# A change to a kernel

A Trainium2 kernel in raw Bass. Each change is traced through the code before it is run; then its result is given, and at the end why.

## The inputs

From the reference program:

~~~python
kernel_name = 'mk_gnn_preln_d1_gnn_r32_5e6e5a'
_drawn_inputs = setup_inputs
def setup_inputs(seed: int=0):
    np.random.seed(seed)
    _w = jnp.asarray
    def _rec_inputs():
        import jax
        import jax.numpy as jnp
        _gk = jax.random.key(seed)
        x = -0.0003713 + 1 * jax.random.normal(jax.random.fold_in(_gk, 1), (50000, 256), jnp.float32)
        src = jax.random.randint(jax.random.fold_in(_gk, 2), (25000,), 0, 50000, jnp.int32)
        dst = jnp.minimum((50000 * jax.random.uniform(jax.random.fold_in(_gk, 3), (25000,)) ** 2.0).astype(jnp.int32), 49999)
        _o = jnp.argsort(dst, stable=True)
        src = src[_o]
        dst = dst[_o]
        edge_attr_256 = -6.47781e-05 + 0.999943 * jax.random.normal(jax.random.fold_in(_gk, 12), (25000, 256), jnp.float32)
        return (x, src, dst, edge_attr_256)
    x, src, dst, edge_attr_256 = _rec_inputs()
    def _L0_gnn_setup():
        import jax, jax.numpy as jnp
        import numpy as np
        N_NODES = 50000
        N_EDGES = 25000
        DIM2 = 256
        N_TYPES = 256
        N_HEADS = 4
        TEMP = 1.0
        key = jax.random.key(seed)
        ks = jax.random.split(key, 8)
        src_embedding = jax.random.normal(ks[0], (N_NODES, DIM2), jnp.float32)
        edge_embedding = jax.random.normal(ks[1], (N_EDGES, DIM2), jnp.float32)
        src_idx = jax.random.randint(ks[2], (N_EDGES,), 0, N_NODES)
        dst_idx = jax.random.randint(ks[3], (N_EDGES,), 0, N_NODES)
        W_fc = jax.random.normal(ks[4], (N_TYPES, DIM2), jnp.float32) / np.sqrt(DIM2)
        b_fc = jnp.zeros((N_TYPES,), jnp.float32)
        Q = jax.random.normal(ks[5], (N_HEADS, N_TYPES), jnp.float32) / np.sqrt(N_TYPES)
        Wg = jax.random.normal(ks[6], (N_HEADS, N_TYPES), jnp.float32) / np.sqrt(N_TYPES)
        bg = jnp.zeros((N_HEADS,), jnp.float32)
        return {'src_embedding': src_embedding, 'edge_embedding': edge_embedding, 'W_fc': W_fc, 'b_fc': b_fc, 'Q': Q, 'Wg': Wg, 'bg': bg, 'src_idx': src_idx, 'dst_idx': dst_idx}
    _L0_gnn_all = _L0_gnn_setup()
    _L0_gnn_in = {k: v for k, v in _L0_gnn_all.items() if k in ('W_fc', 'b_fc', 'Q', 'Wg', 'bg')}
    del _L0_gnn_all
    return {'x': x, 'src': src, 'dst': dst, 'edge_attr_256': edge_attr_256, 'L0_gnn_W_fc': _L0_gnn_in['W_fc'], 'L0_gnn_b_fc': _L0_gnn_in['b_fc'], 'L0_gnn_Q': _L0_gnn_in['Q'], 'L0_gnn_Wg': _L0_gnn_in['Wg'], 'L0_gnn_bg': _L0_gnn_in['bg']}
def setup_inputs(seed=0):
    import zlib
    import numpy as np
    out = dict(_drawn_inputs(seed))
    spreads = {'L0_gnn_b_fc': (0.0, 0.737), 'L0_gnn_bg': (0.0, 0.8)}
    factors = {'L0_gnn_Q': 6.237, 'L0_gnn_Wg': 8.0}
    for name, (base, spread) in spreads.items():
        noise = np.random.default_rng([zlib.crc32(name.encode()), seed]).standard_normal(out[name].shape)
        drawn = base * np.exp(spread * noise) if base else spread * noise
        out[name] = jnp.asarray(drawn.astype(out[name].dtype))
    for name, factor in factors.items():
        out[name] = (out[name] * factor).astype(out[name].dtype)
    return out
~~~

## The kernel

This version passes the check below. Parts that the changes do not touch are left out, as marked.

~~~python
from contextlib import ExitStack
import concourse.bass as bass
from concourse import mybir
F32 = mybir.dt.float32
I32 = mybir.dt.int32
ALU = mybir.AluOpType
ACT = mybir.ActivationFunctionType
AX = mybir.AxisListType
P = 128
BIG = 1.0e30
LN_EPS = 1e-5
BODY = 16
ADD_LAG, TURN_LAG, RELU_LAG, MUL_LAG, OUT_LAG = 1, 2, 3, 4, 6
def gnn_layer(nc, x, src, dst, edge_attr, w_fc, b_fc, q_w, g_w, b_g, out):
    N, D = x.shape
    E = src.shape[0]
    T = w_fc.shape[0]
    H = q_w.shape[0]
    K = 2 * H
    C = 2 * H + 1
    KD, KT = D // P, T // P
    TILES = -(-E // P)
    LAST = E - (TILES - 1) * P
    BLK = -(-TILES // P)
    TP = BLK * P
    NODES = -(-N // P)
    NP1 = NODES + 1
    PAD = 1 << 16
    SHIFT = P.bit_length() - 1
    NT = T + K
    RING = 124
    QUADS = -(-TILES // 4)
    STAGE = 8
    SPILL = TILES - RING - STAGE
    BEHIND = 12
    AHEAD_OF_PE = 36
    FIRST = 8
    TAIL = 16
    PARTS, PART = 4, 147
    COLS = PARTS * PART
    COUNT_ROW = 96
    TURNS_IN = (0, 1, 6)
    assert RING % 4 == 0 and SPILL % STAGE == 0 and SPILL <= RING and TILES % 4 == 0
    LN_GROUPS = ([(t, 1) for t in (0, 1)] + [(t, 2) for t in (2, 4, 6)] + [(t, 4) for t in range(8, TILES - 8, 4)]
                 + [(t, 2) for t in range(TILES - 8, TILES - 2, 2)] + [(t, 1) for t in (TILES - 2, TILES - 1)])
    LN_GROUP_OF = [g for g, (t0, n) in enumerate(LN_GROUPS) for _ in range(n)]
    MEASURED_IN = ([-3, -2, -1, -1, 0, 1, 2, 3, 4, 4, 5, 5] + [t - 6 for t in range(12, TILES - 8)]
                   + [TILES - 12, TILES - 11] + [t - 4 for t in range(TILES - 6, TILES - 2)]
                   + [t - 3 for t in (TILES - 2, TILES - 1)])
    COLLECTED_IN = [MEASURED_IN[t0 + n - 1] for t0, n in LN_GROUPS]
    assert len(LN_GROUP_OF) == len(MEASURED_IN) == TILES and MEASURED_IN == sorted(MEASURED_IN)
    assert all(c + 2 < t0 + 1 for c, (t0, n) in zip(COLLECTED_IN, LN_GROUPS))
    GROUP = 4
    GROUPS = -(-NODES // GROUP)
    STEPS = TILES + NODES - 1
    AHEAD = 12
    HALF = AHEAD // 2
    TURNS = STEPS // AHEAD
    NEEDS = STEPS // HALF
    WORDS = 2 * HALF
    HALVES = -(-STEPS // HALF)
    THREES = -(-(N // (GROUP * P)) // 3)
    POS = 12
    SLOTS = POS // 4
    assert STEPS % HALF and HALF % 3 == 0 and STEPS + AHEAD < 1024 and GROUPS < 128 and POS <= 16
    assert all((j * 683) >> 13 == j // POS for j in range(NODES))
    assert COLS == HALVES * HALF and TILES - P <= COUNT_ROW and THREES * 3 <= P
    FULL = N // (GROUP * P)
    assert GROUPS == FULL + 1 and FULL % 2 == 1
    LAST_WHOLE = (N - FULL * GROUP * P) // P
    XS, YS = 4, 4
    PERIOD = 12
    ROUNDS = FULL // PERIOD
    BY_POOL = (0,)
    assert FULL % 4 == 1 and (FULL - 1) % 4 in BY_POOL
    assert PERIOD % SLOTS == 0 and PERIOD % XS == 0 and LAST_WHOLE == 2 and N % P and FULL % PERIOD == 1
    scratch = nc.dram_tensor("p_spill", [SPILL // 4 * P, 4 * T], F32).ap()
    words_out = nc.dram_tensor("words", [P, 16], I32).ap()
    with ExitStack() as ctx:
        def sb(name, shape, dt=F32):
            return ctx.enter_context(nc.sbuf_tensor(name, shape, dt))
        def sem(name):
            return ctx.enter_context(nc.semaphore(name))
        bank = ctx.enter_context(nc.psum_tensor("bank", [P, 8, 512], F32))
        p_keep = sb("p_keep", [P, RING + STAGE, T])
        arena = sb("arena", [P, 10240])
        logits = sb("logits", [P, TP, K])
        w_all = sb("w_all", [P, KD, NT])
        bias = sb("bias", [P, NT])
        ident = sb("ident", [P, P])
        ones = sb("ones", [P, P])
        step_tile = sb("step_tile", [P, STEPS])
        rel = sb("rel", [P, STEPS])
        wgt = sb("wgt", [P, STEPS])
        dst_f = sb("dst_f", [P, BLK, P])
        idx = sb("idx", [P, TP], I32)
        spread = sb("spread", [P, AHEAD, P])
        zero = sb("zero", [P, 1])
        stats = sb("stats", [P, BODY, 6])
# ... lines 100 to 102 left out
        eps = sb("eps", [P, 1])
        bg_b = sb("bg_b", [P, H])
        column = sb("column", [P, P], I32)
        tab = sb("tab", [P, 48])
# ... lines 107 to 123 left out
        RW = BLK * P
# ... lines 125 to 128 left out
        def small(base, o, *dims):
            n = 1
            for d in dims:
                n *= d
            flat_ = base[:, o:o + n]
            names = "abcd"[:len(dims)]
            if len(dims) > 1:
                flat_ = flat_.rearrange("p (" + " ".join(names) + ") -> p " + " ".join(names),
                                        **{k: d for k, d in zip(names[1:], dims[1:])})
            return flat_, o + n
# ... lines 139 to 187 left out
        after = tail[:, o:o + BLK * COLS].rearrange("p (b s) -> p b s", b=BLK); o += BLK * COLS
# ... lines 189 to 207 left out
        step_of = tab[:, o:o + BLK]; o += BLK
        assert o <= 48
        o = 16
        words = tab_i[:, 0:16]
# ... lines 212 to 215 left out
        low_i, high_i = tab_i[0:THREES, o:o + 1], tab_i[0:THREES, o + 1:o + 2]; o += 2
        assert o <= 48
        pads_set = sem("pads_set")
        tile_0_in = sem("tile_0_in")
# ... lines 220 to 223 left out
        w_turned, qg_turned, q_t_ready = sem("w_turned"), sem("qg_turned"), sem("q_t_ready")
        wq_done, w_ready = sem("wq_done"), sem("w_ready")
        table_step, table_summed, rows_copied = sem("table_step"), sem("table_summed"), sem("rows_copied")
        words_stored, words_in = sem("words_stored"), sem("words_in")
        dve_step, pool_step = sem("dve_step"), sem("pool_step")
        node_step = sem("node_step")
        sums_ready, mean_ready, selected = sem("sums_ready"), sem("mean_ready"), sem("selected")
        gain_ready, by_first_done = sem("gain_ready"), sem("by_first_done")
        gathered = [sem(f"gathered{k}") for k in range(BODY)]
        ea_in = [sem(f"ea_in{k}") for k in range(4)]
        stats_done, mv_done = sem("stats_done"), sem("mv_done")
        std_done, rstd_done, norm_ready = sem("std_done"), sem("rstd_done"), sem("norm_ready")
        ln_done, added, turned, relu_done = sem("ln_done"), sem("added"), sem("turned"), sem("relu_done")
        multiplied, p_out, padded = sem("multiplied"), sem("p_out"), sem("padded")
        spilled = [sem("spilled0"), sem("spilled1")]
        next_in = sem("next_in")
        rows_turned, rows_read = sem("rows_turned"), sem("rows_read")
        keep_turned, keep_set = sem("keep_turned"), sem("keep_set")
        ends_ready, ends_turned = sem("ends_ready"), sem("ends_turned")
        chain_ready, chain_turned = sem("chain_ready"), sem("chain_turned")
        diff_ready, exp_done = sem("diff_ready"), sem("exp_done")
        c_ready, wgt_summed, wgt_ready = sem("c_ready"), sem("wgt_summed"), sem("wgt_ready")
        spread_ready, stepped = sem("spread_ready"), sem("stepped")
        p_ready, zeroed = sem("p_ready"), sem("zeroed")
        reloaded = [sem("reloaded0"), sem("reloaded1")]
        sig_done, summed, last_summed = sem("sig_done"), sem("summed"), sem("last_summed")
        x_in = [sem(f"x_in{k}") for k in range(XS)]
        x_pool = [sem(f"x_pool{k}") for k in range(XS)]
        stored = [sem(f"stored{k}") for k in range(YS)]
        def rows_of(t):
            return LAST if t == TILES - 1 else P
        def x_row(t):
            return p_keep[0:rows_of(t), t, :] if t < RING else xg[0:rows_of(t), t % BODY, :]
        bound_by_shape = "the slot is below RING + STAGE and the place below POS by how the table is made"
        block = ctx.enter_context(nc.Block())
        @block.sync
        def _(sp):
            for half in range(2):
                sp.sem_inc(spilled[half], 16)
            ea_rows = edge_attr[0:(TILES - 1) * P, :].rearrange("(t p) d -> p t d", p=P)
            def load_ea(quad):
                if quad >= 4:
                    sp.wait_ge(added, 4 * quad - BODY + 4)
                to = ea[:, 4 * (quad % 4):4 * (quad % 4) + 4, :]
                if quad < QUADS - 1:
                    sp.dma_start(to, ea_rows[:, 4 * quad:4 * quad + 4, :]).then_inc(ea_in[quad % 4], 16)
                else:
                    sp.dma_start(to[:, 0:3, :], ea_rows[:, 4 * quad:4 * quad + 3, :]).then_inc(ea_in[quad % 4], 16)
                    sp.dma_start(to[0:LAST, 3, :], edge_attr[(TILES - 1) * P:E, :]).then_inc(ea_in[quad % 4], 16)
            def spill(n4):
                half = (n4 // 4) % 2
                sp.wait_ge(p_out, (RING + n4 + 4) // 2)
                sp.dma_start(scratch[n4 // 4 * P:(n4 // 4 + 1) * P, :],
                             p_keep[:, RING + 4 * half:RING + 4 * half + 4, :].rearrange("p t d -> p (t d)")
                             ).then_inc(spilled[half], 16)
            whole = (TILES - 1) * P
            def load_tiles(tile, dram, e0, done_):
                n = (whole - e0) // P - P
                sp.dma_start(tile[:, 0, :], dram[e0:e0 + P * P].rearrange("(t e) -> t e", e=P)).then_inc(done_, 16)
                sp.dma_start(tile[0:n, 1, :], dram[e0 + P * P:whole].rearrange("(t e) -> t e", e=P)).then_inc(done_, 16)
                sp.dma_start(tile[n:n + 1, 1, 0:LAST], dram[whole:E].rearrange("(t e) -> t e", t=1)).then_inc(done_, 16)
            with nc.allow_non_contiguous_dma(reason="the indices of the first tiles, turned, once"):
                sp.dma_start(idx[:, 0:1], src[0:P].rearrange("(t e) -> e t", e=P)).then_inc(tile_0_in, 16)
# ... lines 287 to 327 left out
            for half in range(2):
                sp.wait_ge(spilled[half], 16 + 16 * len(range(half, SPILL // 4, 2)))
            sp.wait_ge(words_in, 64)
            sp.wait_ge(c_ready, 1)
            sp.sem_inc(p_ready, RING)
            def reload(quad, half):
                steps = sp.value_load(free_of[:, bass.ds(4 * quad + 3, 1)], min_val=AHEAD + 1, max_val=STEPS + AHEAD)
                sp.wait_ge(stepped, steps)
                sp.dma_start(p_keep[:, bass.ds(4 * quad, 4), :].rearrange("p t d -> p (t d)"),
                             scratch[bass.ds(quad * P, P), :]).then_inc(reloaded[half], 16)
# ... lines 338 to 351 left out
        def _(pool):
# ... lines 353 to 363 left out
            pool.iota(count_i, pattern=[[1, COLS]], base=0, channel_multiplier=0).then_inc(const_set, 1)
            pool.memset(logits[:, TILES - 1:TP, :], 0.0).then_inc(const_set, 1)
            pool.wait_ge(tile_0_in, 16)
            for t in range(TILES):
# ... lines 368 to 376 left out
                if t >= AHEAD_OF_PE:
                    pool.wait_ge(multiplied, t - AHEAD_OF_PE + 1)
                if t >= RING + BODY:
                    pool.wait_ge(ln_done, t - BODY + 1)
# ... lines 381 to 405 left out
            def add_four(g0, first, more):
                for slot in range(4):
                    pool.wait_ge(sig_done, g0 + slot + 1)
                    if first or slot not in BY_POOL:
                        pool.wait_ge(x_in[slot], g0 * 4 + 16)
                    else:
                        pool.wait_ge(x_pool[slot], g0 * 4)
                    pool.tensor_tensor(yout[:, slot, :, :], yout[:, slot, :, :], xin[:, slot, :, :],
                                       ALU.add).then_inc(summed, 1)
                    if slot in more:
                        pool.wait_ge(summed, g0 + slot + 1)
                        pool.dma_start(xin[:, slot, :, :], x_later[:, bass.ds((g0 + slot + XS) * GROUP, GROUP), :]
                                       ).then_inc(x_pool[slot], 16)
            add_four(0, True, BY_POOL)
            with pool.Fori(1, FULL // 4 - 1) as four:
                add_four(four * 4, False, BY_POOL)
            add_four(FULL - FULL % 4 - 4, False, [k for k in BY_POOL if FULL - FULL % 4 + k < FULL])
        @block.scalar
        def _(act):
            def normalize(t):
                m, n = t % BODY, rows_of(t)
                act.wait_ge(norm_ready, LN_GROUP_OF[t] + 1)
                if t >= 4:
                    act.wait_ge(turned, t - 4 + 1)
                nc.scalar.activation(u[0:n, t % 4, :], x_row(t), ACT.Relu, bias=negmr[0:n, m:m + 1],
                                     scale=rstd[0:n, m:m + 1]).then_inc(ln_done, 1)
            def relu(t):
                n = rows_of(t)
                act.wait_ge(turned, t + 1)
                if t >= 4:
                    act.wait_ge(multiplied, t - 4 + 1)
                nc.scalar.activation(msg_t[:, t % 4, :, 0:n],
                                     bank[:, TURNS_IN[t % len(TURNS_IN)], 0:D].rearrange("p (c e) -> p c e", c=KD)[:, :, 0:n],
                                     ACT.Relu).then_inc(relu_done, 1)
            def root(g):
                (t, n), m = LN_GROUPS[g], LN_GROUPS[g][0] % BODY
                act.wait_ge(mv_done, t + n)
                nc.scalar.activation(rstd[:, m:m + n], mv[:, m:m + n, 1], ACT.Sqrt, bias=eps[:, 0:1]).then_inc(std_done, 1)
            act.dma_start(w_nat, w_fc.rearrange("(c p) d -> p c d", p=P)).then_inc(w_in, 16)
            act.dma_start(qg[0:H, :], q_w).then_inc(w_in, 16)
            act.dma_start(qg[H:K, :], g_w).then_inc(w_in, 16)
            with nc.allow_non_contiguous_dma(reason="one column of biases, once"):
                act.dma_start(b_col, b_fc.rearrange("(c p) -> p c", p=P)).then_inc(b_in, 16)
            act.dma_start(bias[:, 0:T], b_fc.rearrange("(a n) -> a n", a=1).broadcast_to([P, T])).then_inc(b_in, 16)
            act.dma_start(bg_b[:, :], b_g.rearrange("(a n) -> a n", a=1).broadcast_to([P, H])).then_inc(b_in, 16)
            def copy_rows(to, n):
                act.wait_ge(table_summed, n + 2)
                nc.scalar.activation(to, bank[:, 7, 0:to.shape[1]], ACT.Copy).then_inc(rows_copied, 1)
            act.wait_ge(const_set, 10)
            for k in range(MEASURED_IN[0], TILES + RELU_LAG):
                if 0 <= k < TILES:
                    normalize(k)
                if 0 <= k - RELU_LAG:
                    relu(k - RELU_LAG)
                for g in range(len(LN_GROUPS)):
                    if COLLECTED_IN[g] == k - 1:
                        root(g)
                if k == 34:
                    copy_rows(rel[:, 0:PART], 0)
                elif k == 38:
                    copy_rows(rel[:, PART:2 * PART], 1)
                elif k == 42:
                    copy_rows(rel[:, 2 * PART:3 * PART], 2)
                elif k == 46:
# ... lines 470 to 475 left out
            def load_x(g, slot):
                act.dma_start(xin[:, slot, :, :], x_rows[:, bass.ds(g * GROUP, GROUP), :]).then_inc(x_in[slot], 16)
# ... lines 478 to 481 left out
            turned_keep = bank[0:C, 5, :].rearrange("p (s t) -> p s t", s=2)
            nc.scalar.activation(keep_row, turned_keep, ACT.Copy).then_inc(keep_set, 1)
            nc.scalar.activation(keep_neg, turned_keep, ACT.Copy, scale=BIG, bias=-BIG).then_inc(keep_set, 1)
            act.wait_ge(diff_ready, 1)
            nc.scalar.activation(w_run, w_run, ACT.Exp).then_inc(exp_done, 1)
# ... lines 487 to 492 left out
            def clear(z):
                nc.scalar.activation(bank[:, 2 * z:2 * z + 2, :], zero[:, 0:1].unsqueeze(2).broadcast_to([P, 2, 512]),
                                     ACT.Copy).then_inc(zeroed, 1)
            nc.scalar.activation(eps[:, 0:1], zero[:, 0:1], ACT.Sigmoid)
            act.wait_ge(rows_read, 1)
# ... lines 498 to 503 left out
            def load_last_x():
                slot = FULL % XS
                act.dma_start(xin[:, slot, 0:LAST_WHOLE, :],
                              x[FULL * GROUP * P:last_row, :].rearrange("(t p) d -> p t d", p=P)
                              ).then_inc(x_in[slot], 16)
                act.dma_start(xin[0:N % P, slot, LAST_WHOLE, :], x[last_row:N, :]).then_inc(x_in[slot], 16)
            def places(z, n):
                return bank[:, 2 * z:2 * z + 2, :].rearrange("p b (h t) -> p (b h) t", h=2)[:, 0:n, :]
            def sigmoid(g, k, steps):
                act.wait_ge(stepped, steps)
                nc.scalar.activation(yout[:, k % YS, :, :], places(k % SLOTS, GROUP), ACT.Sigmoid).then_inc(sig_done, 1)
            def steps_of(three):
                word = act.value_load(done_of[:, bass.ds(three, 1)], min_val=0, max_val=(1 << 30) - 1)
                return word & 1023, (word >> 10) & 1023, word >> 20
            def store(g, slot):
                act.wait_ge(summed, g + 1)
                act.dma_start(o_rows[:, bass.ds(g * GROUP, GROUP), :], yout[:, slot, :, :]).then_inc(stored[slot], 16)
            def store_last_whole():
                act.wait_ge(last_summed, 1)
                act.dma_start(o_rows[:, (FULL - 1) * GROUP:FULL * GROUP, :], yout[:, (FULL - 1) % YS, :, :]
                              ).then_inc(stored[(FULL - 1) % YS], 16)
# ... lines 525 to 573 left out
            for k in range(YS):
                act.wait_ge(stored[k], 16 * len(range(k, GROUPS, YS)) + (16 if k == slot else 0))
        @block.tensor
        def _(pe):
            pe.wait_ge(const_set, 10)
            pe.wait_ge(src_f32, 1)
            for b in range(BLK):
                last = nc.tensor.transpose(bank[:, 6, b * P:(b + 1) * P], src_f[:, b, :], ident[:, :])
            last.then_inc(src_turned, 1)
            pe.wait_ge(w_in, 48)
            for c in range(KD):
                for t in range(KT):
# ... lines 586 to 591 left out
            last.then_inc(qg_turned, 1)
            pe.wait_ge(q_t_ready, 1)
            pe.wait_ge(b_in, 48)
            for c in range(KD + 1):
                for t in range(KT):
# ... lines 597 to 601 left out
            def sum_small():
                pe.wait_ge(table_step, 13)
                for j in range(HALF):
                    for b in range(BLK):
# ... lines 606 to 612 left out
                nc.tensor.matmul(bank[:, 7, HALF + 3:HALF + 4], dst_f[:, 0, :], ident[:, 0:1],
                                 start=True, stop=True).then_inc(table_summed, 1)
            def sum_rel(part):
                if part:
                    pe.wait_ge(rows_copied, part)
                else:
                    pe.wait_ge(table_step, 16)
                for b in range(BLK):
                    n = (P, COUNT_ROW + 1)[b]
                    last = nc.tensor.matmul(bank[:, 7, 0:PART], change[0:n, b, :],
                                            after[0:n, b, part * PART:(part + 1) * PART],
                                            start=(b == 0), stop=(b == BLK - 1))
                last.then_inc(table_summed, 1)
            def sum_tiles(half):
                pe.wait_ge(rows_copied, PARTS + half)
                for b in range(BLK):
                    n = rows_in_block[b]
                    last = nc.tensor.matmul(bank[:, 7, 0:2 * PART], ones[0:n, :],
                                            after[0:n, b, half * 2 * PART:(half + 1) * 2 * PART],
                                            start=(b == 0), stop=(b == BLK - 1))
                last.then_inc(table_summed, 1)
            def turn(t):
                n = rows_of(t)
                pe.wait_ge(added, t + 1)
                if t >= len(TURNS_IN):
                    pe.wait_ge(relu_done, t - len(TURNS_IN) + 1)
                for c in range(KD):
                    last = nc.tensor.transpose(bank[:, TURNS_IN[t % len(TURNS_IN)], c * P:c * P + n],
                                               u[0:n, t % 4, c * P:(c + 1) * P], ident[0:n, 0:n])
                last.then_inc(turned, 1)
            def multiply(t):
                n = rows_of(t)
                pe.wait_ge(relu_done, t + 1)
                if t >= 4:
                    pe.wait_ge(p_out, (t - 4) // 2 + 1)
                for c in range(KD):
                    last = nc.tensor.matmul(bank[0:n, 2 + t % 4, 0:NT], msg_t[:, t % 4, c, 0:n], w_all[:, c, :],
                                            start=(c == 0), stop=(c == KD - 1))
                last.then_inc(multiplied, 1)
            pe.wait_ge(idx_ready, 1)
            for k in range(TILES + MUL_LAG):
                if 0 <= k - TURN_LAG < TILES:
                    turn(k - TURN_LAG)
                if k == MUL_LAG:
                    pe.wait_ge(w_ready, 1)
                if 0 <= k - MUL_LAG:
                    multiply(k - MUL_LAG)
# ... lines 660 to 664 left out
                    sum_rel(1)
                elif k == 40:
                    sum_rel(2)
                elif k == 44:
                    sum_rel(3)
                elif k == 48:
                    sum_tiles(0)
                elif k == 52:
                    sum_tiles(1)
            pe.wait_ge(p_out, TILES // 2)
            for k in range(K):
                for b in range(BLK):
                    last = nc.tensor.transpose(bank[:, k // 2, (k % 2) * TP + b * P:(k % 2) * TP + (b + 1) * P],
                                               logits[:, b * P:(b + 1) * P, k], ident[:, :])
                if k in (1, H - 1, K - 1):
                    last.then_inc(rows_turned, 1)
            def turn_ends(cols, m, b0):
                for side in range(2):
                    for b in range(BLK):
                        last = nc.tensor.transpose(bank[0:m, b0, side * TP + b * P:side * TP + (b + 1) * P],
                                                   cols(b, side), ident[:, :])
                return last
            def turn_chain(m, count):
                pe.wait_ge(chain_ready, count)
                for b in range(BLK):
                    for side in range(2):
                        o = 2 * P + (2 * b + side) * C
                        last = nc.tensor.transpose(bank[:, 7, o:o + m], chain[0:m, side, b * P + side:(b + 1) * P + side],
                                                   ident[0:m, 0:m])
                last.then_inc(chain_turned, 1)
            edge_of = lambda b, side: b * P + (P - 1) * side
            pe.wait_ge(node_step, 8)
            turn_ends(lambda b, side: keep_cols[:, b, side, :], C, 5).then_inc(keep_turned, 1)
            pe.wait_ge(ends_ready, 1)
            turn_ends(lambda b, side: top[:, :, edge_of(b, side)], H, 6).then_inc(ends_turned, 1)
            turn_chain(H, 1)
            pe.wait_ge(ends_ready, 2)
            turn_ends(lambda b, side: own[:, b, side, :], C, 6).then_inc(ends_turned, 1)
            turn_chain(C, 2)
            pe.wait_ge(selected, BLK)
            pe.wait_ge(c_ready, 1)
            c_of = lambda b: run[:, 8, b * P:(b + 1) * P]
            for n, o, cols in ((7, 2 * P, slice(0, P)), (6, 0, slice(P, STEPS))):
# ... lines 708 to 713 left out
            def steps(half, s0, k0, n, apart=3):
# ... lines 715 to 717 left out
                for k in range(n):
                    if k % apart == 0:
                        pe.wait_ge(spread_ready, s0 + k0 + min(k + apart, n))
                    p_at = nc.s_assert_within(words[k], 0, (RING + STAGE - 1) * T,
                                              skip_runtime_bounds_check_because=bound_by_shape)
                    place = nc.s_assert_within(words[HALF + k], 0, (POS - 1) * T,
                                               skip_runtime_bounds_check_because=bound_by_shape)
                    nc.tensor.matmul(places[:, bass.ds(place, T)], spread[:, k0 + k, :], p_rows[:, bass.ds(p_at, T)],
                                     start=False, stop=True, skip_group_check=True).then_inc(stepped, 1)
            pe.wait_ge(words_in, 64)
            pe.sem_inc(stepped, AHEAD)
            steps(0, 0, 0, HALF, 1)
            steps(1, 0, HALF, HALF)
            with pe.Fori(1, TURNS) as turn:
                for h in range(2):
                    steps(2 * turn + h, turn * AHEAD, h * HALF, HALF)
# ... lines 734 to 737 left out
        def _(dve):
            steps = [0]
            def then(ins):
                steps[0] += 1
                ins.then_inc(dve_step, 1)
                dve.wait_ge(dve_step, steps[0])
            v = nc.vector
            v.memset(src_i, 0).then_inc(pads_set, 1)
            v.memset(dst_i, PAD).then_inc(pads_set, 1)
            v.memset(later_i, PAD).then_inc(pads_set, 1)
            v.memset(next_i[:, :, :], -1).then_inc(pads_set, 1)
            v.memset(words, 0).then_inc(pads_set, 1)
            dve.wait_ge(const_set, 10)
            v.tensor_copy(tile_f[:, :], tile_i[:, :])
            dve.wait_ge(src_in, 48)
            v.tensor_copy(src_f, src_i).then_inc(src_f32, 1)
            dve.wait_ge(src_turned, 1)
            v.tensor_copy(idx[:, FIRST:TP], bank[:, 6, FIRST:TP]).then_inc(idx_ready, 1)
            dve.wait_ge(w_turned, 1)
            v.tensor_copy(w_all[:, :, 0:T], bank[:, 7, :].rearrange("p (c t) -> p c t", c=KD))
            dve.wait_ge(qg_turned, 1)
            v.tensor_copy(q_t, bank[:, 5, 0:KT * K].rearrange("p (c k) -> p c k", c=KT)).then_inc(q_t_ready, 1)
            def finish_weights():
                dve.wait_ge(wq_done, 1)
                v.tensor_copy(w_all[:, :, T:NT], bank[:, 4, 0:KD * K].rearrange("p (c k) -> p c k", c=KD))
                then(v.tensor_copy(bias[:, T:NT], bank[:, 4, KD * K:(KD + 1) * K]))
                v.tensor_tensor(bias[:, T + H:NT], bias[:, T + H:NT], bg_b[:, :], ALU.add).then_inc(w_ready, 1)
            def table_work(k):
                if k == 4:
                    dve.wait_ge(pads_set, 5)
                    dve.wait_ge(dst_in, 48)
                    v.tensor_copy(dst_f[:, :, :], dst_i).then_inc(table_step, 1)
                elif k == 5:
                    dve.wait_ge(table_step, 1)
                    v.tensor_scalar(node_of[:, :], dst_f[:, :, P - 1], float(N - 1), None, ALU.min).then_inc(table_step, 1)
                elif k == 6:
# ... lines 774 to 808 left out
                elif k == 27:
                    dve.wait_ge(table_step, 14)
                    v.tensor_tensor(node_nj, step_nj, tile_nj, ALU.subtract).then_inc(table_step, 1)
                elif k == 28:
                    dve.wait_ge(table_step, 17)
# ... lines 814 to 830 left out
                elif k == 34:
                    v.tensor_scalar(slot_nj, tile_nj, float(RING), -float(RING), ALU.is_ge, ALU.mult).then_inc(table_step, 1)
                elif k == 35:
                    dve.wait_ge(table_step, 24)
# ... lines 835 to 886 left out
            def node_work(k):
# ... lines 888 to 894 left out
                elif k == 64:
                    dve.wait_ge(node_step, 3)
                    v.tensor_scalar(neg, joins, 1.0, BIG, ALU.subtract, ALU.mult).then_inc(node_step, 1)
                elif k == 66:
                    v.tensor_tensor(cm, next_f[:, :, :], dst_f[:, :, 0:P:P - 1], ALU.is_equal).then_inc(node_step, 1)
# ... lines 900 to 907 left out
                elif k == 74:
                    v.tensor_scalar(cneg, cm, 1.0, BIG, ALU.subtract, ALU.mult).then_inc(node_step, 1)
                elif k == 76:
                    v.tensor_scalar(wneg, one_node, 1.0, BIG, ALU.subtract, ALU.mult).then_inc(node_step, 1)
                elif k in (78, 79):
                    v.tensor_tensor_scan(in_first[:, blk], same[:, blk], ones[:, :], 0.0, ALU.mult, ALU.add
# ... lines 914 to 933 left out
                elif k == 100:
                    dve.wait_ge(rows_copied, PARTS + 2)
                    v.tensor_scalar(bank[:, 7, P:2 * P], column[:, :], dst_0, None, ALU.subtract).then_inc(node_step, 1)
            def measure(t):
                m, n = t % BODY, rows_of(t)
                dve.wait_ge(gathered[m], 16 * (t // BODY) + 16)
                v.bn_stats(stats[0:n, m, :], x_row(t)).then_inc(stats_done, 1)
            def add_edge(t):
                n, q = rows_of(t), (t // 4) % 4
                dve.wait_ge(ln_done, t + 1)
                dve.wait_ge(ea_in[q], 16 * (t // BODY) + 16 + (16 if t // 4 == QUADS - 1 else 0))
                v.tensor_tensor(u[0:n, t % 4, :], u[0:n, t % 4, :], ea[0:n, t % BODY, :], ALU.add).then_inc(added, 1)
            def evict_two(t):
                b = 2 + t % 4
                if t < RING:
                    slot = t
                else:
                    slot = RING + (t - RING) % STAGE
                    if t >= RING + STAGE:
                        dve.wait_ge(spilled[(slot - RING) // 4], 16 * ((t - RING) // STAGE) + 16)
                if t + 2 < TILES:
                    dve.wait_ge(multiplied, t + 2)
                    v.tensor_tensor(logits[:, t:t + 2, :], bank[:, b:b + 2, T:NT],
                                    bias[:, T:NT].unsqueeze(1).broadcast_to([P, 2, K]), ALU.add)
                    v.tensor_tensor(p_keep[:, slot:slot + 2, :], bank[:, b:b + 2, 0:T],
                                    bias[:, 0:T].unsqueeze(1).broadcast_to([P, 2, T]), ALU.add).then_inc(p_out, 1)
                else:
                    v.memset(p_keep[:, slot + 1, :], 0.0).then_inc(padded, 1)
                    dve.wait_ge(multiplied, t + 2)
                    v.tensor_tensor(logits[:, t, :], bank[:, b, T:NT], bias[:, T:NT], ALU.add)
                    v.tensor_tensor(logits[0:LAST, t + 1, :], bank[0:LAST, b + 1, T:NT], bias[0:LAST, T:NT], ALU.add)
                    v.tensor_tensor(p_keep[:, slot, :], bank[:, b, 0:T], bias[:, 0:T], ALU.add)
                    dve.wait_ge(padded, 1)
                    v.tensor_tensor(p_keep[0:LAST, slot + 1, :], bank[0:LAST, b + 1, 0:T], bias[0:LAST, 0:T], ALU.add
                                    ).then_inc(p_out, 1)
            def collect(g):
                t, n = LN_GROUPS[g]
                dve.wait_ge(stats_done, t + n)
                for a in range(t, t + n):
                    rows, m = rows_of(a), a % BODY
                    v.bn_aggr(mv[0:rows, m, :], stats[0:rows, m, :]).then_inc(mv_done, 1)
            def invert(g):
                (t, n), m = LN_GROUPS[g], LN_GROUPS[g][0] % BODY
                dve.wait_ge(std_done, g + 1)
                v.reciprocal(rstd[:, m:m + n], rstd[:, m:m + n]).then_inc(rstd_done, 1)
                dve.wait_ge(rstd_done, g + 1)
                v.scalar_tensor_tensor(negmr[:, m:m + n], mv[:, m:m + n, 0], -1.0, rstd[:, m:m + n],
                                       ALU.mult, ALU.mult).then_inc(norm_ready, 1)
            for k in range(MEASURED_IN[0], TILES + OUT_LAG):
                if 0 <= k - ADD_LAG < TILES:
                    add_edge(k - ADD_LAG)
                if k % 2 and 0 <= k - OUT_LAG - 1 < TILES:
                    evict_two(k - OUT_LAG - 1)
                for g in range(len(LN_GROUPS)):
                    if COLLECTED_IN[g] == k - 2:
                        invert(g)
                for t in range(TILES):
                    if MEASURED_IN[t] == k:
                        measure(t)
                for g in range(len(LN_GROUPS)):
# ... lines 994 to 999 left out
            dve.wait_ge(turned, TILES)
            dve.wait_ge(multiplied, TILES)
            row = lambda k: bank[:, k // 2, (k % 2) * RW:(k % 2 + 1) * RW]
            at_ends = lambda a, k: a.rearrange("p k (b e) -> p b e k", b=BLK)[:, :, 0:P:P - 1, 0:k]
# ... lines 1004 to 1018 left out
            for n in range(H, K):
                ins = v.tensor_tensor_scan(run[:, n, :], same, row(n), 0.0, ALU.mult, ALU.add)
            ins.then_inc(rows_read, 1)
            dve.wait_ge(rows_read, 1)
            v.scalar_tensor_tensor(run[:, H:K, :], same_next.unsqueeze(1).broadcast_to([P, H, RW]), 1.0, run[:, H:K, :],
                                   ALU.subtract, ALU.mult)
            def link(k, keeps, pad, ops, count):
                dve.wait_ge(ends_turned, count)
                ends = bank[0:k, 6, :].rearrange("p (s t) -> p s t", s=2)
                v.memset(chain_pads, pad)
                v.tensor_tensor_scan(chain[0:k, 0, 1:TP + 1], keeps[0:k, 0, :], ends[:, 1, :], pad, *ops)
                then(v.tensor_tensor_scan(chain[0:k, 1, 0:TP][:, ::-1], keeps[0:k, 1, ::-1], ends[:, 0, ::-1], pad, *ops))
                dve.sem_inc(chain_ready, 1)
# ... lines 1032 to 1043 left out
            then(v.tensor_tensor(m_all, m_all, ex, ALU.max))
            v.tensor_tensor(ex, own_top, m_all, ALU.subtract).then_inc(diff_ready, 1)
            for n in range(K):
                ins = v.tensor_tensor_scan(tot[:, n, ::-1], same_next[:, ::-1], run[:, n, ::-1], 0.0,
# ... lines 1048 to 1060 left out
            then(v.tensor_tensor(run[:, 4, :], run[:, 4, :], run[:, 5, :], ALU.max))
            v.tensor_tensor(run[:, 0:H, :], run[:, 0:H, :], over_h(run[:, 4, :]), ALU.subtract).then_inc(diff_ready, 1)
            dve.wait_ge(chain_turned, 2)
            flat3 = lambda a: a.rearrange("p b s k -> p (b s) k")
# ... lines 1065 to 1073 left out
            then(v.tensor_reduce(flat2(mx), flat3(mn), AX.X, ALU.max))
            v.tensor_tensor(mn, mn, for_k(mx, H), ALU.subtract).then_inc(diff_ready, 1)
            sums, total = tot[:, 0:H, :], run[:, 8, :]
            dve.wait_ge(exp_done, 3)
# ... lines 1078 to 1109 left out
            def spreads(s0, k0, n):
                dve.wait_ge(stepped, s0 + k0 + n)
                for k in range(k0, k0 + n):
                    v.tensor_scalar(spread[:, k, :], bank[:, 7, P:2 * P], rel[:, bass.ds(s0 + k, 1)],
                                    wgt[:, bass.ds(s0 + k, 1)], ALU.is_equal, ALU.mult).then_inc(spread_ready, 1)
            def need_word(n):
                return dve.value_load(needs_of[:, bass.ds(n, 1)], min_val=257, max_val=(1 << 15) - 1)
            def need(n):
                word = need_word(n)
                dve.wait_ge(p_ready, word & 255)
                dve.wait_ge(zeroed, word >> 8)
# ... lines 1121 to 1154 left out
_INS = ['x', 'src', 'dst', 'edge_attr_256', 'L0_gnn_W_fc', 'L0_gnn_b_fc', 'L0_gnn_Q', 'L0_gnn_Wg', 'L0_gnn_bg']
_OUTS = [((50000, 256), 'float32')]
def kernel(**inputs):
# ... lines 1158 to 1163 left out
    for name in _INS:
        a = _np.ascontiguousarray(inputs[name])
        arrays[f"in_{name}_dram"] = a
        args.append(nc.dram_tensor(f"in_{name}_dram", a.shape, _mybir.dt.from_np(a.dtype), kind="ExternalInput").ap())
    for i, (shape, dtype) in enumerate(_OUTS):
        dt = _mybir.dt.from_np(_np.dtype(dtype))
        args.append(nc.dram_tensor(f"out_{i}_dram", shape, dt, kind="ExternalOutput").ap())
# ... lines 1171 to 1174 left out
~~~

## The check

Each version is built for the chip and then run in the instruction-level simulator with its race detector on. The run must end, and the outputs must be finite and agree with the reference within bounds. A version can fail by a data race, a semaphore race, a deadlock, NaN or inf, wrong values, a read of memory that it has not written, or a refusal by the build. The simulator fills memory that was never written with NaN and refuses most reads of bytes that still belong to an earlier tile. The race detector takes semaphore waits and drains, with what follows from them, as order. Queue order serves between TensorE's matmuls and transposes, except in the row-tile case below; on another engine it does not order a compute instruction's write after an earlier compute instruction's read, whatever the distance. It also counts as data races, when nothing orders them, two engines on one PSUM bank and 32-partition quadrant, reads included; two matmuls from different row tiles of one tiling mode into one bank and quadrant; and two Pool instructions in which different Q7 cores both read or both write the same 16 partitions, the cores being counted from each operand's start partition. A wait on an engine's compute instruction covers its earlier compute instructions. Most reads of SBUF or PSUM bytes last written under another tensor's name are refused, padding included.

## Change 1, to the kernel above

~~~diff
--- before.py
+++ after.py
@@ -2,6 +2,7 @@
 import concourse.bass as bass
 from concourse import mybir
 F32 = mybir.dt.float32
+BF16 = mybir.dt.bfloat16
 I32 = mybir.dt.int32
 ALU = mybir.AluOpType
 ACT = mybir.ActivationFunctionType
@@ -87,6 +88,8 @@
         logits = sb("logits", [P, TP, K])
         w_all = sb("w_all", [P, KD, NT])
         bias = sb("bias", [P, NT])
+        bias_parts = sb("bias_parts", [P, NT], BF16)
+        part_rows = sb("part_rows", [P, P], BF16)
         ident = sb("ident", [P, P])
         ones = sb("ones", [P, P])
         step_tile = sb("step_tile", [P, STEPS])
@@ -234,7 +237,8 @@
         stats_done, mv_done = sem("stats_done"), sem("mv_done")
         std_done, rstd_done, norm_ready = sem("std_done"), sem("rstd_done"), sem("norm_ready")
         ln_done, added, turned, relu_done = sem("ln_done"), sem("added"), sem("turned"), sem("relu_done")
-        multiplied, p_out, padded = sem("multiplied"), sem("p_out"), sem("padded")
+        multiplied, padded = sem("multiplied"), sem("padded")
+        p_by_dve, p_by_act = sem("p_by_dve"), sem("p_by_act")
         spilled = [sem("spilled0"), sem("spilled1")]
         next_in = sem("next_in")
         rows_turned, rows_read = sem("rows_turned"), sem("rows_read")
@@ -252,6 +256,19 @@
         stored = [sem(f"stored{k}") for k in range(YS)]
         def rows_of(t):
             return LAST if t == TILES - 1 else P
+        def by_act(pair_):
+            return pair_ % 2 == 0
+        assert not by_act(TILES // 2 - 1)
+        ACT_BEFORE = [sum(by_act(q) for q in range(n)) for n in range(TILES // 2 + 1)]
+        def wait_p(engine, pairs):
+            engine.wait_ge(p_by_act, ACT_BEFORE[pairs])
+            if pairs > ACT_BEFORE[pairs]:
+                engine.wait_ge(p_by_dve, pairs - ACT_BEFORE[pairs])
+        def p_place(t):
+            return t if t < RING else RING + (t - RING) % STAGE
+        def wait_spilled(engine, t):
+            if t >= RING + STAGE:
+                engine.wait_ge(spilled[(p_place(t) - RING) // 4], 16 * ((t - RING) // STAGE) + 16)
         def x_row(t):
             return p_keep[0:rows_of(t), t, :] if t < RING else xg[0:rows_of(t), t % BODY, :]
         bound_by_shape = "the slot is below RING + STAGE and the place below POS by how the table is made"
@@ -272,7 +289,7 @@
                     sp.dma_start(to[0:LAST, 3, :], edge_attr[(TILES - 1) * P:E, :]).then_inc(ea_in[quad % 4], 16)
             def spill(n4):
                 half = (n4 // 4) % 2
-                sp.wait_ge(p_out, (RING + n4 + 4) // 2)
+                wait_p(sp, (RING + n4 + 4) // 2)
                 sp.dma_start(scratch[n4 // 4 * P:(n4 // 4 + 1) * P, :],
                              p_keep[:, RING + 4 * half:RING + 4 * half + 4, :].rearrange("p t d -> p (t d)")
                              ).then_inc(spilled[half], 16)
@@ -437,6 +454,12 @@
                 nc.scalar.activation(msg_t[:, t % 4, :, 0:n],
                                      bank[:, TURNS_IN[t % len(TURNS_IN)], 0:D].rearrange("p (c e) -> p c e", c=KD)[:, :, 0:n],
                                      ACT.Relu).then_inc(relu_done, 1)
+            def evict_by_act(t):
+                b, slot = 2 + t % 4, p_place(t)
+                wait_spilled(act, t)
+                act.wait_ge(multiplied, t + 2)
+                nc.scalar.activation(logits[:, t:t + 2, :], bank[:, b:b + 2, T:NT], ACT.Copy)
+                nc.scalar.activation(p_keep[:, slot:slot + 2, :], bank[:, b:b + 2, 0:T], ACT.Copy).then_inc(p_by_act, 1)
             def root(g):
                 (t, n), m = LN_GROUPS[g], LN_GROUPS[g][0] % BODY
                 act.wait_ge(mv_done, t + n)
@@ -452,11 +475,13 @@
                 act.wait_ge(table_summed, n + 2)
                 nc.scalar.activation(to, bank[:, 7, 0:to.shape[1]], ACT.Copy).then_inc(rows_copied, 1)
             act.wait_ge(const_set, 10)
-            for k in range(MEASURED_IN[0], TILES + RELU_LAG):
+            for k in range(MEASURED_IN[0], TILES + OUT_LAG):
                 if 0 <= k < TILES:
                     normalize(k)
-                if 0 <= k - RELU_LAG:
+                if 0 <= k - RELU_LAG < TILES:
                     relu(k - RELU_LAG)
+                if k % 2 and 0 <= k - OUT_LAG - 1 < TILES and by_act((k - OUT_LAG - 1) // 2):
+                    evict_by_act(k - OUT_LAG - 1)
                 for g in range(len(LN_GROUPS)):
                     if COLLECTED_IN[g] == k - 1:
                         root(g)
@@ -642,12 +667,17 @@
                 last.then_inc(turned, 1)
             def multiply(t):
                 n = rows_of(t)
+                if t >= 4:
+                    pair_ = (t - 4) // 2
+                    if by_act(pair_):
+                        pe.wait_ge(p_by_act, ACT_BEFORE[pair_ + 1])
+                    else:
+                        pe.wait_ge(p_by_dve, pair_ + 1 - ACT_BEFORE[pair_ + 1])
+                nc.tensor.matmul(bank[0:n, 2 + t % 4, 0:NT], part_rows[:, 0:n], bias_parts[:, :], start=True, stop=False)
                 pe.wait_ge(relu_done, t + 1)
-                if t >= 4:
-                    pe.wait_ge(p_out, (t - 4) // 2 + 1)
                 for c in range(KD):
                     last = nc.tensor.matmul(bank[0:n, 2 + t % 4, 0:NT], msg_t[:, t % 4, c, 0:n], w_all[:, c, :],
-                                            start=(c == 0), stop=(c == KD - 1))
+                                            start=False, stop=(c == KD - 1))
                 last.then_inc(multiplied, 1)
             pe.wait_ge(idx_ready, 1)
             for k in range(TILES + MUL_LAG):
@@ -671,7 +701,7 @@
                     sum_tiles(0)
                 elif k == 52:
                     sum_tiles(1)
-            pe.wait_ge(p_out, TILES // 2)
+            wait_p(pe, TILES // 2)
             for k in range(K):
                 for b in range(BLK):
                     last = nc.tensor.transpose(bank[:, k // 2, (k % 2) * TP + b * P:(k % 2) * TP + (b + 1) * P],
@@ -747,6 +777,10 @@
             v.memset(later_i, PAD).then_inc(pads_set, 1)
             v.memset(next_i[:, :, :], -1).then_inc(pads_set, 1)
             v.memset(words, 0).then_inc(pads_set, 1)
+            then(v.memset(part_rows[:, :], 0.0))
+            for row_ in (0, 64, 96):
+                ins = v.memset(part_rows[row_:row_ + 1, :], 1.0)
+            then(ins)
             dve.wait_ge(const_set, 10)
             v.tensor_copy(tile_f[:, :], tile_i[:, :])
             dve.wait_ge(src_in, 48)
@@ -761,7 +795,15 @@
                 dve.wait_ge(wq_done, 1)
                 v.tensor_copy(w_all[:, :, T:NT], bank[:, 4, 0:KD * K].rearrange("p (c k) -> p c k", c=KD))
                 then(v.tensor_copy(bias[:, T:NT], bank[:, 4, KD * K:(KD + 1) * K]))
-                v.tensor_tensor(bias[:, T + H:NT], bias[:, T + H:NT], bg_b[:, :], ALU.add).then_inc(w_ready, 1)
+                then(v.tensor_tensor(bias[:, T + H:NT], bias[:, T + H:NT], bg_b[:, :], ALU.add))
+                then(v.tensor_copy(bias_parts[:, :], bias[:, :]))
+                for first_row in (64, 96):
+                    rest = bias[first_row:P, :]
+                    then(v.tensor_tensor(rest, rest, bias_parts[first_row:P, :], ALU.subtract))
+                    ins = v.tensor_copy(bias_parts[first_row:P, :], rest)
+                    if first_row == 64:
+                        then(ins)
+                ins.then_inc(w_ready, 1)
             def table_work(k):
                 if k == 4:
                     dve.wait_ge(pads_set, 5)
@@ -944,28 +986,22 @@
                 dve.wait_ge(ea_in[q], 16 * (t // BODY) + 16 + (16 if t // 4 == QUADS - 1 else 0))
                 v.tensor_tensor(u[0:n, t % 4, :], u[0:n, t % 4, :], ea[0:n, t % BODY, :], ALU.add).then_inc(added, 1)
             def evict_two(t):
-                b = 2 + t % 4
-                if t < RING:
-                    slot = t
+                b, slot = 2 + t % 4, p_place(t)
+                if t + 2 < TILES:
+                    if not by_act(t // 2):
+                        wait_spilled(dve, t)
+                        dve.wait_ge(multiplied, t + 2)
+                        v.tensor_copy(logits[:, t:t + 2, :], bank[:, b:b + 2, T:NT])
+                        v.tensor_copy(p_keep[:, slot:slot + 2, :], bank[:, b:b + 2, 0:T]).then_inc(p_by_dve, 1)
                 else:
-                    slot = RING + (t - RING) % STAGE
-                    if t >= RING + STAGE:
-                        dve.wait_ge(spilled[(slot - RING) // 4], 16 * ((t - RING) // STAGE) + 16)
-                if t + 2 < TILES:
-                    dve.wait_ge(multiplied, t + 2)
-                    v.tensor_tensor(logits[:, t:t + 2, :], bank[:, b:b + 2, T:NT],
-                                    bias[:, T:NT].unsqueeze(1).broadcast_to([P, 2, K]), ALU.add)
-                    v.tensor_tensor(p_keep[:, slot:slot + 2, :], bank[:, b:b + 2, 0:T],
-                                    bias[:, 0:T].unsqueeze(1).broadcast_to([P, 2, T]), ALU.add).then_inc(p_out, 1)
-                else:
+                    wait_spilled(dve, t)
                     v.memset(p_keep[:, slot + 1, :], 0.0).then_inc(padded, 1)
                     dve.wait_ge(multiplied, t + 2)
-                    v.tensor_tensor(logits[:, t, :], bank[:, b, T:NT], bias[:, T:NT], ALU.add)
-                    v.tensor_tensor(logits[0:LAST, t + 1, :], bank[0:LAST, b + 1, T:NT], bias[0:LAST, T:NT], ALU.add)
-                    v.tensor_tensor(p_keep[:, slot, :], bank[:, b, 0:T], bias[:, 0:T], ALU.add)
+                    v.tensor_copy(logits[:, t, :], bank[:, b, T:NT])
+                    v.tensor_copy(logits[0:LAST, t + 1, :], bank[0:LAST, b + 1, T:NT])
+                    v.tensor_copy(p_keep[:, slot, :], bank[:, b, 0:T])
                     dve.wait_ge(padded, 1)
-                    v.tensor_tensor(p_keep[0:LAST, slot + 1, :], bank[0:LAST, b + 1, 0:T], bias[0:LAST, 0:T], ALU.add
-                                    ).then_inc(p_out, 1)
+                    v.tensor_copy(p_keep[0:LAST, slot + 1, :], bank[0:LAST, b + 1, 0:T]).then_inc(p_by_dve, 1)
             def collect(g):
                 t, n = LN_GROUPS[g]
                 dve.wait_ge(stats_done, t + n)
~~~

### Trace

1. Hunks in order.
- `BF16` is defined.
- Two SBUF tensors: `bias_parts` [128, 264] bf16 (528 B per partition) and `part_rows` [128, 128] bf16 (256 B).
- Semaphore `p_out` becomes `p_by_dve` and `p_by_act`.
- Helpers `by_act`, `ACT_BEFORE`, `wait_p`, `p_place`, `wait_spilled`.
- `spill` and PE's wait before the logits transposes use `wait_p`.
- ScalarE gains `evict_by_act` (PSUM banks 2 and 3, `logits`, `p_keep`), a loop to `TILES + OUT_LAG`, and a bound on `relu`.
- `multiply` starts with a bf16 matmul of the bias, ahead of the `relu_done` wait; the fp32 matmuls use `start=False`.
- VectorE fills `part_rows`, and `finish_weights` builds `bias_parts`, changing `bias` in place.
- `evict_two` copies only odd pairs and no longer adds a bias.

2. Constants. E = 25000 gives TILES = 196, LAST = 40, NT = 264, SPILL = 64, 98 pairs. Pair 97 is odd, so the assertion holds. `ACT_BEFORE` is 0, 1, 1, 2, 2, ... 49.

3. Space. The visible tensors are p_keep 135168, arena 40960, logits 8192, w_all 2112, bias 1056, ident and ones 1024, three STEPS tables of 586 columns 7032, dst_f and idx 2048, spread 6144, and about 1.1 KiB of small ones: some 204.8 thousand bytes. The addition makes 784. Against about 212,800 about 7 KiB remain, though lines 100 to 102 and 107 to 123 are left out. No visible line fills that remainder.

4. Do the three bias parts add up to the bias? `bias` holds the same row on every partition: a broadcast DMA for 0:T, and bank 4 plus `bg_b` for the rest. After the first copy every row of `bias_parts` is hi. At `first_row` 64, rows 64 to 127 of `bias` become bias − hi, and those rows of `bias_parts` become mid. At 96, rows 96 to 127 become bias − hi − mid, and their parts lo. `part_rows` has ones at 0, 64 and 96, zeros elsewhere, so the product is hi + mid + lo. The other rows of `bias_parts` are finite, and multiply zero. Three bf16 mantissas keep nearly all of fp32. The values hold.

5. Are those VectorE steps ordered? The skill says a Vector read after write needs a semaphore. Each subtraction and each earlier copy sits in `then(...)`, which waits. The copy for row 64 is waited through `then(ins)`, and the copy for 96 increments `w_ready`. The row memsets of `part_rows` follow a waited full memset; the last is waited. The `bias[:, 0:T]` DMA: PE does `pe.wait_ge(b_in, 48)` before the work behind `wq_done`, which VectorE waits on. Subtraction inputs both start at partition 64, or both at 96, so no quadrant hazard. Does any later code read the altered `bias`? Every printed use was in `evict_two`, and those were removed.

6. Extra `then` calls shift `dve_step`. Its own counter `steps[0]` shifts along, and no printed line waits on it with a fixed number. PE reads the new tensors only past `pe.wait_ge(w_ready, 1)` at k = 4, ahead of `multiply(0)`.

7. Does the bias matmul, now before `relu_done`, overwrite an unread bank? For t = 0 to 3 banks 2 to 5 are fresh apart from set-up: bank 5's `q_t` copy and bank 4's copies lie before `w_ready`. At t = 4 (bank 2) pair_ = 0, by ScalarE: wait `p_by_act` 1. At t = 5, the same. At t = 6 and 7 pair_ = 1: `p_by_dve` ≥ 2 − 1 = 1. At t = 195 pair_ = 95: 96 − 48 = 48, the 48th odd pair, 95. Each evictor increments on its second read, and the wait covers its first. Closed.

8. Accumulation. The bias matmul has `start=True` over [0:n, 264]; two fp32 matmuls follow over the same region with `start=False`. Nothing else goes into that bank between. The first clears has_written there and sets the bits, so the others add in fp32. For n = 40 the output begins at partition 0 too. Both bf16 operands lie in SBUF on 128 rows, 264 columns within one bank.

9. PSUM conflicts between evictors. Pair even means t % 4 = 0, banks 2 and 3, ScalarE; odd means banks 4 and 5, VectorE. They never meet. PE's next write waits as in step 7. Later transposes into banks 0 to 3 follow `wait_p(pe, 98)`: 49 and 49.

10. `p_keep` as both x and result. For t < 124 slot t holds x, read by `bn_stats` on VectorE and by `normalize` on ScalarE. May ScalarE overwrite it? `act.wait_ge(multiplied, t + 2)` follows from relu, turned, added, ln_done, and before that norm_ready, after the stats. So its own read and VectorE's are covered through semaphores, not through queue order.

11. Staging slots. At t = 132 the place is 124; the wait is 32 on `spilled[0]`: the initial 16 and the spill of tiles 124 to 127. That spill waits `wait_p(sp, 64)`: 32 and 32, exactly pairs 0 to 63. At t = 188 the wait is 144 = 16 + 8 × 16, all eight spills of half 0. At t = 194 VectorE waits on half 1, place 130. A second spill of a half needs pairs whose evictors have already waited, so one DMA per semaphore is in flight.

12. Could ScalarE now block the pipeline? At k = 139 it evicts t = 132 after `normalize(139)` and `relu(136)`, needing multiplied 134. `multiply(133)` needs relu 133 (k = 136), pair 64 (t = 128, ScalarE k = 135). PE's turns before it need `added` up to 136, reached by VectorE at k = 137; its inverts there use roots of ScalarE step 136 or earlier. The spill needs t = 126, VectorE step 133. The printed `load_ea` waits lag on `added`, which VectorE can advance as before; the loop that interleaves SP's loads and spills is left out. No cycle in what is printed.
First trip: k = 7, t = 0, multiplied 2: `multiply(1)` needs `relu(1)` at k = 4. Last ScalarE eviction: k = 199, t = 192, inside the bound 202; `relu` is now held below 196.

13. Waits removed from VectorE: `multiplied` for even pairs. Reuse of stats, mv, rstd and negmr rests on `ln_done` in `add_edge`, which stays. Before arena reuse it still waits `turned` and `multiplied` at TILES. ScalarE's evictions touch no arena tensor. The later readers of `p_keep` and `logits` are PE, which waited both counts, and DMAs that follow PE's steps.

14. Operands. ScalarE Copy from two PSUM banks into fp32 SBUF is allowed; the skill says Copy appears in every table set. Pool's memset of `logits` column 195 onward precedes through `const_set` 10.

15. Weighing. No fault is found. The riskiest new access is ScalarE writing `p_keep` slots that held x or an unspilled tile; `act.wait_ge(multiplied, t + 2)` and `wait_spilled(act, t)` close it. Remaining doubt lies in left-out lines and in the builder's view of a mixed bf16 and fp32 accumulation group. The forecast is a pass.

Verdict before the run: it passes the check (chance of passing: 84 in 100).

### Result

The version passed the check. It also gave the right result on a Trainium2 chip.

## Why change 1 passed

A near version failed with a data race:

~~~text
PsumBankConflict: PSUM bank conflict (core 0): Activation READ(bank) and the earlier DVE READ(bank) both use PSUM bank 2, partitions 0-31, and nothing orders them: the earlier instruction is DVE instruction #68 and engine Activation is only synchronized with DVE instructions through #62.
Prior Instruction I-6224 : DVE TensorCopy wait:S[multiplied]>=2 out=[dt.float32@logits_set:[[2048, 128], [1, 16]]] in=[dt.float32@bank_set+1280:[[4096, 128], [512, 2], [1, 8]]]  update:S[logits_out]++1
[cut]
~~~

From that version to this one (the hunks that bear on the fault; 5 others are left out):

~~~diff
--- before.py
+++ after.py
@@ -458,4 +459,5 @@
                 wait_spilled(act, t)
                 act.wait_ge(multiplied, t + 2)
+                nc.scalar.activation(logits[:, t:t + 2, :], bank[:, b:b + 2, T:NT], ACT.Copy)
                 nc.scalar.activation(p_keep[:, slot:slot + 2, :], bank[:, b:b + 2, 0:T], ACT.Copy).then_inc(p_by_act, 1)
             def root(g):
@@ -989,8 +989,8 @@
                 b, slot = 2 + t % 4, p_place(t)
                 if t + 2 < TILES:
-                    dve.wait_ge(multiplied, t + 2)
-                    v.tensor_copy(logits[:, t:t + 2, :], bank[:, b:b + 2, T:NT]).then_inc(logits_out, 1)
                     if not by_act(t // 2):
                         wait_spilled(dve, t)
+                        dve.wait_ge(multiplied, t + 2)
+                        v.tensor_copy(logits[:, t:t + 2, :], bank[:, b:b + 2, T:NT])
                         v.tensor_copy(p_keep[:, slot:slot + 2, :], bank[:, b:b + 2, 0:T]).then_inc(p_by_dve, 1)
                 else:
~~~

The easiest place to break is the split of eviction between two engines: every pair of PSUM banks now has a ScalarE or a VectorE reader. What keeps it right is that one engine makes both reads of a pair. `evict_by_act` copies `bank[:, b:b + 2, T:NT]` and `bank[:, b:b + 2, 0:T]`; in `evict_two` both reads stand under `if not by_act(t // 2)` or, for the last pair, in the outer `else`. With `b = 2 + t % 4`, an even pair is banks 2 and 3 on ScalarE, an odd pair banks 4 and 5 on VectorE.

The near version left the `logits` copy of every pair to VectorE, while ScalarE copied `p_keep` of the even ones. Its message names a DVE TensorCopy that waits `S[multiplied]>=2`, reads `bank_set+1280` (2 × 512 + 256, so bank 2 from column T) and increments `logits_out`: pair 0. The Activation read is likely the `p_keep` copy in `evict_by_act(0)`. Both wait only for `multiplied` 2, and the printed lines of `evict_by_act` do not wait for `logits_out`; hence DVE #68 against order through #62. The columns differ, but the message's rule is bank and partitions, reads included. The Trainium skill's PSUM page states the same and measured ScalarE-read against VectorE-read as an error. The near version on a chip: not run.

Bank reuse holds because `multiply` waits for the pair's evictor before its bias matmul.

The trace in hindsight. The forecast was right. Step 9 decided it, with step 7 for the reuse of the banks; its bank numbers recount correctly.

Step 12 is one step late: `turn(135)` needs `added` 136, which `add_edge(135)` gives at VectorE step 136, not 137; its conclusion stands.

Step 13 errs twice. "Waits removed from VectorE: `multiplied` for even pairs" is short: the `spilled` wait of even pairs leaves VectorE too, and moves to ScalarE through `wait_spilled(act, t)`. "DMAs that follow PE's steps" are given as readers of `p_keep`; the printed DMA that waits on `stepped`, in `reload`, writes it.

Step 15 ranks the `p_keep` slots as riskiest; the near version failed at a shared bank instead.

The pass settles, for this build, the bf16 bias matmul opening an fp32 group and the space sum, which rested partly on left-out lines, as did step 12 for SP's loop.

To carry over. When PSUM eviction is split between ScalarE and VectorE, list for each bank and 32-partition quadrant every read by each engine, disjoint columns included: either one engine makes all of them, or a wait stands between the two, since a common wait on the matmul orders neither against the other.
